# A change to a kernel

A Trainium2 kernel in raw Bass. Each change is traced through the code before it is run; then its result is given, and at the end why.

## The inputs

From the reference program:

~~~python
kernel_name = 'mk_flamingo_gated_d1_seqx_r4_7100e9'
~~~

The reference program's inputs, by name, type and shape:

~~~text
x: float32 [32, 112, 256]
ctx_1024: float32 [32, 375, 256]
g_xattn: float32 [1]
g_ffn: float32 [1]
L0_xattn_wq: float32 [256, 256]
L0_xattn_bq: float32 [256]
L0_xattn_wk: float32 [256, 256]
L0_xattn_bk: float32 [256]
L0_xattn_wv: float32 [256, 256]
L0_xattn_bv: float32 [256]
L0_xattn_wo: float32 [256, 256]
L0_xattn_bo: float32 [256]
L0_ffn_router_w: float32 [256, 8]
L0_ffn_w1: float32 [256, 1024]
L0_ffn_b1: float32 [1024]
L0_ffn_w2: float32 [1024, 256]
L0_ffn_b2: float32 [256]
~~~

## The kernel

This version passes the check below. Parts that the changes do not touch are left out, as marked.

~~~python
from contextlib import ExitStack
import concourse.bass as bass
from concourse import mybir
F32 = mybir.dt.float32
F32R = mybir.dt.float32r
ALU = mybir.AluOpType
ACT = mybir.ActivationFunctionType
AX = mybir.AxisListType
NB, SQ, D = 32, 112, 256
SK = 375
SKP = SK + 1
NH, DH = 16, 16
NPAIR = NH // 2
FF, NE = 1024, 8
GB = 2
NG = NB // GB
TOK = GB * SQ
DC = D // 128
FC = FF // 128
KC, KN = 3, SK // 3
SCALE = float(DH) ** -0.5
EPS = 1e-5
# ... lines 23 to 31 stand in the diff
        word, _, late = word.replace("-", "+-").partition("+")
        name, _, i = word.partition(".")
# ... lines 34 to 81 stand in the diff
    plan, last, kept = {}, 1, {}
    for k in range(FIRST, LAST + 1):
        for stage in order_of(k):
            op, i, late = stage
# ... lines 86 to 95 left out
BANKS = bank_plan()
class At:
    def __init__(self, it, k):
# ... lines 99 to 104 stand in the diff
        self.order = order_of(k)
        self.exists = not isinstance(it, int) or 0 <= k < NB
    def shift(self, d):
        return At(self.it, self.k + d)
    def count(self, per, off=0):
# ... lines 110 to 115 stand in the diff
    for s, v in waits:
        if past(v):
            engine.wait_ge(s, v)
            engine.sem_inc(passed, 1)
def build(nc, x, ctxT, g_xattn, g_ffn, wq, bq, wk, bk, wv, bv, wo, bo, wr, w1, b1, w2, b2, out):
    with ExitStack() as ctx:
        def sb(name, shape, dt=F32):
            return ctx.enter_context(nc.sbuf_tensor(name, shape, dt))
        def ps(name):
            return ctx.enter_context(nc.psum_tensor(name, [128, 512], F32))
        def sem(name):
            return ctx.enter_context(nc.semaphore(name))
# ... lines 128 to 134 stand in the diff
        W2 = [sb("W2_HI", [128, FC, D], F32R), sb("W2_LO", [128, FC, D], F32R)]
        BQ = sb("BQ", [128, DC])
# ... lines 137 to 140 left out
        B2 = sb("B2", [SQ, D])
        GATE = sb("GATE", [128, 2])
        TG = sb("TG", [128, 2])
        IDENT = sb("IDENT", [128, 128])
# ... lines 145 to 152 left out
        XN = sb("XN", [SQ, GB, D])
        XT = [sb("XT_HI", [128, DC, TOK], F32R), sb("XT_LO", [128, DC, TOK], F32R)]
        QHI = sb("QHI", [128, DC, TOK], F32R)
        QLO = sb("QLO", [128, DC, TOK], F32R)
        QS = sb("QS", [128, 2, 2, NPAIR, TOK], F32R)
# ... lines 158 to 164 stand in the diff
        PROBS = sb("PROBS", [128, KC * NH * SQ])
# ... lines 166 to 172 stand in the diff
        VE2 = sb("VE2", [SQ, GB])
        RSTD2 = sb("RSTD2", [SQ, GB])
        HG = sb("HG", [128, HR, TOK])
        HT = [sb("HT_HI", [128, FC, TOK], F32R), sb("HT_LO", [128, FC, TOK], F32R)]
# ... lines 177 to 184 left out
        WT = sb("WT", [SQ, GB])
        QD = nc.dram_tensor("q_parts", (2, 2, 64, DC * TOK), F32, kind="Internal").ap()
        S_BANK = [ps("S0"), ps("S1")]
        T_BANK = [ps("T0"), ps("T1")]
        P_BANK = [ps("P0"), ps("P1")]
        OT = ps("OT")
        TR = ps("TR")
        sp_passed = sem("sp_passed")
        dve_passed = sem("dve_passed")
        pool_passed = sem("pool_passed")
        wk_loaded = sem("wk_loaded")
# ... lines 196 to 201 stand in the diff
        wr_split = sem("wr_split")
        w_split = sem("w_split")
        bias_loaded = sem("bias_loaded")
        proj_loaded = sem("proj_loaded")
        rest_loaded = sem("rest_loaded")
# ... lines 207 to 228 left out
        xthi_done = sem("xthi_done")
        xtlo_done = sem("xtlo_done")
# ... lines 231 to 245 left out
        mt_ready = sem("mt_ready")
        mhi_done = sem("mhi_done")
        mlo_done = sem("mlo_done")
# ... lines 249 to 251 left out
        pv_done = sem("pv_done")
        au_done = sem("au_done")
        ot_turned = sem("ot_turned")
# ... lines 255 to 260 stand in the diff
        stats2_done = sem("stats2_done")
# ... lines 262 to 265 left out
        x2t_ready = sem("x2t_ready")
        x2thi_done = sem("x2thi_done")
        x2tlo_done = sem("x2tlo_done")
# ... lines 269 to 274 left out
        lg_ready = sem("lg_ready")
# ... lines 276 to 280 left out
        pr_done = sem("pr_done")
# ... lines 282 to 297 stand in the diff
        THIRD = NH * SQ
# ... lines 299 to 304 stand in the diff
            c = slice(2 * (i - 4), 2 * (i - 3))
            return (w2[c.start * 128:c.stop * 128].rearrange("(c p) n -> p c n", p=128),
                    W_IN.rearrange("p (c n) -> p c n", c=2), W2[0][:, c, :], W2[1][:, c, :])
        def head(h):
            return 2 * NPAIR // DC * (h // 2 % DC) + 2 * (h // 2 // DC) + h % 2
        def move_k(engine, b, high):
            for p in (0, 2, 1, 3):
                slots = KS[32 if high else 0:96 if high else 32, b.ring, DC * p:DC * (p + 1), :]
                part = (KHI if high else KLO)[32 * p:32 * p + 32, :, :].rearrange("p c n -> p (c n)").bitcast(F32)
                if high:
                    part = part.unsqueeze(1).to_broadcast([32, 2, DC * SKP])
                engine.dma_start(slots.rearrange("p c n -> p (c n)").bitcast(F32),
                                 part).then_inc(khi_moved if high else klo_moved, 16)
        SPLIT = {"wk": (WK_IN, WK, wk_loaded, wk_split), "wq": (WQ_IN, WQ, wq_loaded, wq_split),
# ... lines 319 to 325 left out
        def _(sp):
            def load(dst, src, loaded):
                sp.dma_start(dst, src).then_inc(loaded, 16)
# ... lines 329 to 336 left out
            def step(now):
                for op, i, late in now.order:
                    b = now.shift(-late)
                    nxt, nn, n4 = b.shift(1), b.shift(2), b.shift(4)
                    prv, ng, pg = b.shift(-1), b.shift(GB), b.shift(-LAG)
                    if op == "ld":
# ... lines 343 to 355 left out
                        if i == 6:
                            load(BV[:, :], bv.partition_broadcast(KN), proj_loaded)
                            for col, src in enumerate((g_xattn, g_ffn)):
                                load(GATE[:, col:col + 1], src.partition_broadcast(128), proj_loaded)
                        if i == 7:
                            load(X[:, 1, :, :], x[GB:2 * GB].rearrange("j q d -> q j d"), x_loaded[1])
                    if op == "lw":
# ... lines 363 to 379 stand in the diff
                        sp.dma_start(QS[96:97, prv.gpar, :, :, cols].bitcast(F32), MHI[:, :].bitcast(F32)).then_inc(m_loaded, 16)
                        held(sp, sp_passed, (mlo_done, prv.count(1, 1)))
                        sp.dma_start(QS[97:98, prv.gpar, :, :, cols].bitcast(F32), MLO[:, :].bitcast(F32)).then_inc(m_loaded, 16)
# ... lines 383 to 395 left out
                    if op == "cl" and n4.exists:
                        src = ctxT[n4.k:n4.k + 1].rearrange("o p (c n) -> (o p) c n", c=DC)
# ... lines 398 to 408 left out
                    if op == "xl" and b.exists and b.shift(2 * GB).exists:
                        src = x[at(b.group(GB, 2 * GB), GB)].rearrange("j q d -> q j d")
# ... lines 411 to 419 left out
        def _(pool):
# ... lines 421 to 426 left out
            def step(now):
                for op, i, late in now.order:
# ... lines 429 to 487 left out
                    if op == "l1" and ng.exists:
                        held(pool, pool_passed, (mv1_done, ng.group(GB, GB)))
                        if ng.k == 0:
                            pool.wait_ge(mhalf_done, 1)
                        rstd(MV1[:, :], VE1, RSTD1, ve1_done, rstd1_done, ng.group(1, 1))
# ... lines 493 to 506 stand in the diff
                        pool.tensor_tensor(X[:, nxt.gquad, :, :], X[:, nxt.gquad, :, :],
                                           BO[:, :].unsqueeze(1).to_broadcast([SQ, GB, D]), ALU.add).then_inc(xb_done, 1)
                        latest[0] = (xb_done, nxt.group(1, 1))
            run(pool, step)
        @block.scalar
        def _(act):
            def step(now):
                for stage in now.order:
                    op, i, late = stage
# ... lines 516 to 529 stand in the diff
                            act.wait_ge(st_ready, nn.count(12, -36))
                        act.wait_ge(khi_done if i == 0 else klo_done, nn.count(2, 2))
                        move_k(act, nn, i == 0)
                    if op == "cx":
                        act.wait_ge(ct_loaded, 16)
                        act.activation(CT[0][:, 0, :, 0:SK], CTRAW[:, :, :], ACT.Copy).then_inc(ct_hi_done, 1)
# ... lines 536 to 538 left out
                    if op == "mt" and prv.exists:
# ... lines 540 to 546 stand in the diff
                        act.wait_ge(k_ready, nn.count(2, i + 1))
                        if past(nn.count(64)):
                            act.wait_ge(khi_moved, nn.count(64))
                        act.activation(KHI[:, i, :], bank[:, 0:SKP], ACT.Identity,
# ... lines 551 to 559 stand in the diff
                        act.wait_ge(q_ready, ng.group(DC, i + 1))
                        if past(ng.group(32)):
                            act.wait_ge(qhi_stored, ng.group(32))
# ... lines 563 to 574 left out
                    if op == "au" and prv.exists:
                        act.wait_ge(pv_done, prv.count(4, 4))
                        if past(prv.count(1)):
                            act.wait_ge(ot_turned, prv.count(1))
                        act.activation(AU[:, :], OT[:, 0:4 * SQ], ACT.Copy).then_inc(au_done, 1)
                    if op == "n2" and pp2.exists:
# ... lines 581 to 591 stand in the diff
                            free = (i - HR) // 2 + 1
                            act.wait_ge(*((odd_split, free) if (i - HR) % 2 else (htlo_done, pg.group(FC, free))))
# ... lines 594 to 600 stand in the diff
                    if op == "rx" and pg.exists:
# ... lines 602 to 605 left out
        def _(dve):
            def step(now):
                for stage in now.order:
                    op, i, late = stage
# ... lines 610 to 616 stand in the diff
                    if op == "zq":
                        dve.memset(QS[:, 0, 1, :, :].bitcast(F32), 0.0).then_inc(qs_high_zeroed, 1)
                    if op == "zo":
                        dve.memset(OT[:, :], 0.0).then_inc(ot_zeroed, 1)
                    if op in SPLIT and op in LOW_ON_DVE:
                        raw_in, parts, _, split = SPLIT[op]
# ... lines 623 to 631 left out
                    if op == "wr":
# ... lines 633 to 635 left out
                        dve.tensor_tensor(WR2[:, :, 1, :], WR[:, :, :], WR2[:, :, 0, :].bitcast(F32),
                                          ALU.subtract).then_inc(wr_split, 1)
                    if op == "mt" and prv.exists:
# ... lines 639 to 645 stand in the diff
                        if i == 0 and past(b.count(1, -1)):
                            dve.wait_ge(mt_ready, b.count(1, -1))
# ... lines 648 to 659 left out
                    if op == "q" and ng.exists:
                        if ng.k == 0:
                            dve.wait_ge(bias_loaded, 32)
                        dve.wait_ge(qhi_done, ng.group(DC, i + 1))
                        if past(ng.group(32)):
                            dve.wait_ge(qlo_stored, ng.group(32))
                        dve.scalar_tensor_tensor(out=QLO[:, i, :], in0=bank[:, 0:TOK],
                                                 scalar=BQ[:, i:i + 1], in1=QHI[:, i, :].bitcast(F32),
# ... lines 668 to 676 stand in the diff
                        turned = TR[0:SQ, 0:512].rearrange("p (s j e) -> p s j e", s=4, j=4)
                        dve.wait_ge(ot_turned, pp2.count(1, 1))
                        dve.reciprocal(RINV[:, :, :], turned[:, :, :, DH]).then_inc(rinv_done, 1)
                        dve.wait_ge(rinv_done, pp2.count(1, 1))
                        if past(pp2.count(1)):
                            dve.wait_ge(an_turned, pp2.count(1))
# ... lines 683 to 688 stand in the diff
                        if pp2.j == 0 and past(pp2.group(16, -16)):
                            dve.wait_ge(out_stored, pp2.group(16, -16))
                        x1 = X1[:, pp2.gpar, pp2.j, :]
# ... lines 692 to 707 left out
                    if op == "xn" and ng.exists:
                        dve.wait_ge(rstd1_done, ng.group(1, 1))
                        for t in range(GB):
                            dve.tensor_scalar(XN[:, t, :], X[:, ng.gquad, t, :], MV1[:, t, 0:1], RSTD1[:, t:t + 1],
                                              ALU.subtract, ALU.mult).then_inc(xn_done, 1)
                    if op in ("xt", "x2t"):
# ... lines 714 to 720 stand in the diff
                        for t in range(GB):
                            dve.tensor_scalar(XN[:, t, :], X1[:, lg.gpar, t, :], MV2[:, lg.gpar, t, 0:1],
                                              RSTD2[:, t:t + 1], ALU.subtract, ALU.mult).then_inc(x2n_done, 1)
# ... lines 724 to 734 left out
                    if op == "rw" and pg.exists:
# ... lines 736 to 753 left out
                        if i == 5:
                            dve.wait_ge(zr_done, pg.group(4, 4))
                            dve.tensor_tensor(WN[:, :, :], PR[:, :, :],
                                              ZR[:, 3, :].unsqueeze(2).to_broadcast([SQ, GB, 2]),
                                              ALU.mult).then_inc(wn_done, 1)
                        if i == 6:
                            dve.wait_ge(wn_done, n)
                            dve.tensor_reduce(WS[:, :], WN[:, :, :], AX.X, ALU.add).then_inc(ws_done, 1)
# ... lines 762 to 775 stand in the diff
                            dve.wait_ge(dn_ready, pg.group(GB))
# ... lines 777 to 790 left out
        def _(pe):
            last = {0: [], 1: [], "TR": []}
            def take(bank, read_sem, value):
                for s, n in last[bank]:
                    pe.wait_ge(s, n)
                last[bank] = [(read_sem, value)]
            def exact(out, lhs, rhs, chunks=range(DC), first=0, last=DC - 1):
                for c in chunks:
                    for n, (a, w) in enumerate(((0, 0), (0, 1), (1, 0))):
                        mm = pe.matmul(out, lhs(a, c), rhs(w, c), start=(c == first and n == 0),
                                       stop=(c == last and n == 2))
                return mm
            def step(now):
                for stage in now.order:
                    op, i, late = stage
                    b = now.shift(-late)
                    nn, prv, pp2 = b.shift(2), b.shift(-1), b.shift(-2)
# ... lines 808 to 816 stand in the diff
                                pe.wait_ge(qs_low_zeroed, 1)
                                pe.wait_ge(qs_high_zeroed, 1)
                            if b.k == GB:
                                pe.wait_ge(qs_next_zeroed, 1)
# ... lines 821 to 826 stand in the diff
                                  KS[0:96, b.ring, i // 2, :], start=True, stop=True).then_inc(s_ready, 1)
                    if op == "st" and prv.exists:
                        pp, k = i // KC, i % KC
# ... lines 830 to 835 left out
                        for r in range(2):
                            pair = 2 * pp + r
                            mm = pe.matmul(T_BANK[i % 2][0:KN, r * 2 * SQ:(r + 1) * 2 * SQ],
# ... lines 839 to 842 left out
                    if op == "pv" and prv.exists:
# ... lines 844 to 850 left out
                        pe.wait_ge(exp_done, prv.count(12, KC * (i + 1)))
                        for k in range(KC):
# ... lines 853 to 859 stand in the diff
                        take("TR", an_done, pp2.count(1, 1))
                        pe.wait_ge(au_done, pp2.count(1, 1))
                        for s in range(4):
                            mm = pe.transpose(TR[0:SQ, s * 128:(s + 1) * 128], AU[:, s * SQ:(s + 1) * SQ],
# ... lines 864 to 873 stand in the diff
                    if op == "wo" and pp2.exists:
# ... lines 875 to 885 stand in the diff
                            pe.wait_ge(wk_split, 2)
                            pe.wait_ge(pads_zeroed, 2)
                        if i == 0:
                            pe.wait_ge(ct_lo_done, nn.count(1, 1))
                        exact(P_BANK[p][:, 0:SKP], lambda part, c: WK[part][:, c, i * 128:(i + 1) * 128],
                              lambda part, c: CT[part][:, nn.par, c, :]).then_inc(k_ready, 1)
                    if op == "v" and nn.exists:
# ... lines 893 to 895 left out
                        if i == 0:
                            pe.wait_ge(ct_lo_done, nn.count(1, 1))
# ... lines 898 to 910 stand in the diff
                        take(p, qlo_done, ng.group(DC, i + 1))
                        if b.k == -GB:
                            pe.wait_ge(wq_split, 2)
                        pe.wait_ge(xtlo_done, ng.group(1, 1))
# ... lines 915 to 931 stand in the diff
                    if op == "rt" and pg.exists:
                        take("TR", lg_done, pg.group(1, 1))
                        if pg.k == 0:
                            pe.wait_ge(wr_split, 2)
                        for t in range(GB):
                            for n, (kc, part) in enumerate((kc, part) for kc in range(DC) for part in XT):
                                mm = pe.matmul(TR[0:SQ, t * 2 * NE:(t + 1) * 2 * NE],
                                               part[:, kc, t * SQ:(t + 1) * SQ],
                                               WR2[:, kc, :, :].rearrange("p h e -> p (h e)"),
                                               start=(n == 0), stop=(n == 2 * DC - 1))
                        mm.then_inc(lg_ready, 1)
# ... lines 943 to 956 stand in the diff
                        mm = exact(P_BANK[p][0:SQ, 0:D], lambda part, c: HT[part][:, c, i * SQ:(i + 1) * SQ],
                                   lambda part, c: W2[part][:, c, :],
                                   range(0, FC // 2) if op == "dh" else range(FC // 2, FC), last=FC - 1)
# ... lines 960 to 998 left out
~~~

## The check

Each version is built for the chip and then run in the instruction-level simulator with its race detector on. The run must end, and the outputs must be finite and agree with the reference within bounds. A version can fail by a data race, a semaphore race, a deadlock, NaN or inf, wrong values, a read of memory that it has not written, or a refusal by the build. The simulator fills memory that was never written with NaN and refuses most reads of bytes that still belong to an earlier tile. The race detector takes semaphore waits and drains, with what follows from them, as order. Queue order serves between TensorE's matmuls and transposes, except in the row-tile case below; on another engine it does not order a compute instruction's write after an earlier compute instruction's read, whatever the distance. It also counts as data races, when nothing orders them, two engines on one PSUM bank and 32-partition quadrant, reads included; two matmuls from different row tiles of one tiling mode into one bank and quadrant; and two Pool instructions in which different Q7 cores both read or both write the same 16 partitions, the cores being counted from each operand's start partition. A wait on an engine's compute instruction covers its earlier compute instructions. Most reads of SBUF or PSUM bytes last written under another tensor's name are refused, padding included.

## Change 1, to the kernel above

~~~diff
--- before.py
+++ after.py
@@ -23,9 +23,11 @@
 LAG = 4
 LAST_PAIR = NB - GB
 RING = 4
+VRING = 3
 VW = DH + 1
 HR = 3
 W_PART = 512
+WO_PART = 2
 def stages(text):
     out = []
     for word in text.split():
@@ -34,48 +36,44 @@
         out.append((name, int(i or 0), int(late or 0)))
     return out
 ORDER = [stages(text) for text in (
-    """st.5+1 dh.0+2 s.11+1 n2+1 dn.0+2 st.6+1 wo+1 x2n+2 st.7+1 s.12+1 st.8+1 dh.1+2 st.9+1 dn.1+2 kd.0+1
-       x2t s.13+1 st.10+1 s.14+1 kd.1+1 ql+1 k.0 k.1 s.15+1 st.11+1 lo.0 rt pv.0+1 pv.1+1 xn rx rw.0 rw.1
-       pv.2+1 mt cl+1 pv.3+1 rw.2 rw.3 s.0 up.0 m s.1 up.1 s.2 up.2 lo.1 s.3 au+1 up.3 s.4 up.4 lo.2 s.5
-       kd.0 up.5 s.6 lo.3 lo.4 up.6 s.7 xl n1 ct s.8 up.7 s.9 v.2+1 ct-1 st.0 s.10 st.1 kd.1 s.11 rw.4 v.0
-       s.12 lo.5 xt s.13 v.1 cl st.2 s.14 st.3 v.2 lo.6 rw.5 st.4 s.15 ol+1 rw.6 q.0 st.5 s.0-1 st.6 q.1""",
-    """mt st.7+1 s.1 st.8+1 s.2 k.0 st.9+1 st.10+1 s.3 k.1 st.11+1 pv.0+1 pv.1+1 pv.2+1 l1-1 pv.3+1 m s.4
-       au+1 rw.7+1 s.5 st.0 v.0 n2+1 s.6 st.1 s.7 v.1 st.2 st.3 s.8 s.9 n1 wo+1 st.4 s.10 qs+1 lo.7+1 xb+2""")]
+    """n1+1 xt mt pv.0+1 pv.1+1 pv.2+1 pv.3+1 m au+1 n2+1 s.0 s.1 q.0 kd.0+1 kd.1+1 s.2 q.1 s.3 st.0 wo+1 s.4 st.1
+       dh.0+2 s.5 st.2 qs dn.0+2 x2n+2 s.6 st.3 xl dh.1+2 s.7 st.4 dn.1+2 ol+2 s.8 st.5 v.0+1 s.9 st.6 v.1+1
+       s.10 st.7 v.2+1 ct s.11 st.8 cl s.12 k.0 st.9 s.13 k.1 st.10 s.14 st.11 s.15""",
+    """n1+1 x2t+1 mt pv.0+1 pv.1+1 pv.2+1 pv.3+1 m au+1 n2+1 s.0 rt+1 s.1 ql kd.0+1 kd.1+1 up.0+1 lo.0+1 s.2 rx+1
+       up.1+1 lo.1+1 s.3 rw.0+1 up.2+1 lo.2+1 s.4 rw.1+1 wo+1 up.3+1 lo.3+1 s.5 rw.2+1 up.4+1 lo.4+1 s.6 rw.3+1
+       up.5+1 lo.5+1 s.7 rw.4+1 up.6+1 lo.6+1 s.8 rw.5+1 up.7+1 lo.7+1 s.9 rw.6+1 st.0 v.0+1 st.1 rw.7+1 l1-1
+       s.10 st.2 v.1+1 st.3 xn-1 s.11 st.4 v.2+1 ct st.5 cl s.12 st.6 xb+2 st.7 s.13 k.0 st.8 st.9 s.14 k.1
+       st.10 st.11 s.15""")]
 SPECIAL = {k: stages(text) for k, text in (
     (-3, """"""),
-    (-2, """zp zq zr ld.3 zi wk ld.2 zh cx wq l1 xn tg ld.1 wv k.0 k.1 xt ct v.0 bo ka.0 ld.0 l1-2 q.0 ld.5 q.1
-       xn-2 xt-2 ld.4 ld.6 v.1 w.0 v.2"""),
-    (-1, """k.0 l1-3 ct v.0 wl xn-3 lw.0 k.1 q.0-1"""),
-    (0, """s.0 s.1 cl+3 q.1 s.2 zy v.1+1 s.3 s.4 s.5 on+1 s.6 v.2+1 s.7 s.8 k.0 s.9 s.10 k.1 s.11 ld.7 qs+2 v.0
-       s.12 ct xl s.13 v.1 w.1 s.14 s.15 kd.1+2 ql+1 v.2 cl+2 s.0-1"""),
-    (1, """mt zo s.1 s.2 kd.0+2 v.0 zv s.3 s.4 v.1 kd.1+2 ct s.5 xt-1 s.6 st.0 xb+2 on+1 st.1 s.7 cl+2 wr k.0
-       st.2 s.8 qs+1 lw.1 s.9 st.3 k.1 st.4 kd.0+1 s.10 q.0-1 cl+1 st.5 s.11 m q.1-1 s.12 st.6 w.2 lw.2 pv.0
-       ct-1 s.13 st.7 s.14 st.8 s.15 v.2"""),
-    (2, """mt pv.1+1 on+1 s.0 s.1 pv.2+1 s.2 s.3 st.9+1 st.10+1 s.4 s.5 kd.1+2 ql+1 st.11+1 s.6 cl+1 st.0 s.7
-       st.1 s.8 st.2 s.9 pv.3+1 w.3 au+1 s.10 s.11 st.3 v.0 s.12 st.4 s.13 v.1 st.5 s.14 st.6 s.15 k.0 w.4
-       s.0-1"""),
-    (3, """mt kd.1+2 s.1 m+1 st.7+1 k.1+1 lw.3 st.8+1 v.2+1 st.9+1 kd.0+2 s.2 s.3 n1+1 xl+1 pv.0+1 st.10+1
-       st.11+1 s.4 pv.1+1 w.5 st.0 st.1 s.5 s.6 pv.2+1 pv.3+1 n2+1 ct au+1 lw.4 st.2 s.7 s.8 k.0 st.3 st.4
-       cl+1 on+1 n1 k.1 st.5 w.6 s.9 s.10 st.6 pv.0 qs+1 wo+1 s.11 n2 m lw.5 v.0 wo st.7 s.12 st.8 pv.1 s.13
-       st.9 x2n+1 v.1 s.14 kd.0+1 s.15 st.10 kd.1+1 lw.6 v.2 st.11 x2t-1 s.0-1 pv.2 pv.3 w.7"""),
-    (4, """mt lo.0 l1 s.1 up.0 s.2 up.1 rt lo.1 lo.2 ql+1 s.3 up.2 au+1 s.4 up.3 lo.3 up.4 s.5 s.6 k.0 lo.4 k.1
-       s.7 s.8 lw.7 kd.0+1 n1 up.5 up.6 ct s.9 up.7 kd.1+1 s.10 v.0 st.0 xn s.11 st.1 n2 s.12 v.1 st.2 lo.5
-       s.13 rx st.3 s.14 xt xb+3 st.4 xl pv.0 m s.15 st.5 st.6 s.0-1 q.0 q.1 lo.6"""),
-    (5, """mt cl+2 st.7+1 s.1 st.8+1 k.0 s.2 rw.0+1 lo.7+1 st.9+1 st.10+1 rw.1+1 l1-1 rw.2+1 rw.3+1 k.1 s.3 ct
-       st.11+1 kd.0+1 kd.1+1 cl+1 pv.1+1 pv.2+1 pv.3+1 s.4 au+1 v.2+1 s.5 st.0 st.1 s.6 v.0 m s.7 st.2 s.8
-       st.3 rw.4+1 wo+1 st.4 qs+1 n1 rw.5+1 rw.6+1 s.9 xb+2 v.1 rw.7+1 s.10"""),
-    (32, """st.5+1 s.11+1 n2+1 pv.0+1 st.6+1 s.12+1 st.7+1 s.13+1 wo+1 s.14+1 st.8+1 st.9+1 s.15+1 x2n+2 dh.0+2
-       mt pv.1+1 pv.2+1 x2t st.10+1 st.11+1 dn.0+2 rt st.0 st.1 rx dh.1+2 st.2 rw.0 rw.1 rw.2 rw.3 st.3 au+1
-       rw.4 pv.3+1 st.4 st.5 dn.1+2 st.6 rw.5 st.7 pv.0 rw.6 rw.7 lo.0 st.8 st.9 pv.1 st.10 st.11 n1 up.0
-       lo.1 up.1 m pv.2 ol+1 lo.2 pv.3 n2"""),
-    (33, """au+1 up.2+1 lo.3+1 up.3+1 lo.4+1 n1 up.4+1 lo.5+1 wo+1 n2 up.5+1 wo up.6+1 up.7+1 x2n+1 dh.0+1 ol
-       dh.1+1"""),
-    (34, """x2t dn.0+2 lo.6+2 rt dn.1+2 lo.7+2 rx rw.0 up.0 up.1 lo.0 rw.1 lo.1 lo.2 up.2 up.3 lo.3 rw.2 rw.3
-       rw.4 up.4 up.5 lo.4 lo.5 up.6 lo.6 ol-1 rw.5 rw.6 up.7 lo.7 dh.0 rw.7 dh.1 dn.0 dn.1"""),
+    (-2, """zp zq zr ld.3 zi wk ld.2 zh cx wq l1 xn tg ld.1 wv k.0 k.1 xt ct v.0 bo ka.0 ld.0 l1-2 q.0 ld.5 q.1 xn-2
+       ld.4 ld.6 v.1 w.0 v.2"""),
+    (-1, """k.0 ct v.0 wl lw.0 k.1 v.1 v.2"""),
+    (0, """s.0 s.1 cl+3 xt s.2 zy q.0 s.3 s.4 q.1 s.5 on+1 s.6 k.0 s.7 s.8 k.1 s.9 v.0 s.10 ld.7 qs+2 v.1 s.11 kd.1+2
+       ql+1 cl+2 kd.0+1 kd.1+1 ct xl s.12 w.1 s.13 v.2 lw.1 s.14 s.15"""),
+    (1, """mt m zo zv cl+2 kd.0+1 kd.1+1 s.0 s.1 qs s.2 s.3 l1-1 xn-1 ct cl+1 s.4 k.0 s.5 st.0 lw.2 on+1 wr s.6 st.1
+       k.1 st.2 s.7 st.3 st.4 s.8 st.5 w.2 s.9 st.6 lw.3 s.10 st.7 s.11 st.8 xb+2 s.12 st.9 s.13 cl st.10 s.14
+       st.11 s.15 ql"""),
+    (2, """n1+1 xt mt pv.0+1 pv.1+1 pv.2+1 pv.3+1 m au+1 n2+1 s.0 s.1 q.0 kd.0+1 kd.1+1 s.2 q.1 s.3 on+1 st.0 wo+1 s.4
+       st.1 dh.0+2 s.5 w.3 st.2 qs dn.0+2 x2n+2 s.6 lw.4 st.3 xl dh.1+2 s.7 st.4 dn.1+2 ol+2 s.8 st.5 v.0+1 s.9
+       w.4 st.6 v.1+1 s.10 lw.5 st.7 v.2+1 ct s.11 st.8 cl s.12 k.0 st.9 s.13 k.1 st.10 s.14 st.11 s.15"""),
+    (3, """n1+1 x2t+1 mt pv.0+1 pv.1+1 pv.2+1 pv.3+1 m au+1 n2+1 s.0 rt+1 s.1 ql kd.0+1 kd.1+1 up.0+1 lo.0+1 s.2 rx+1
+       up.1+1 lo.1+1 s.3 on+1 rw.0+1 up.2+1 lo.2+1 s.4 rw.1+1 wo+1 up.3+1 lo.3+1 s.5 w.5 rw.2+1 up.4+1 lo.4+1
+       s.6 lw.6 rw.3+1 up.5+1 lo.5+1 s.7 rw.4+1 up.6+1 lo.6+1 s.8 rw.5+1 up.7+1 lo.7+1 s.9 w.6 rw.6+1 st.0 v.0+1
+       st.1 rw.7+1 l1-1 s.10 lw.7 st.2 v.1+1 st.3 xn-1 s.11 st.4 v.2+1 ct st.5 cl s.12 st.6 xb+2 st.7 s.13 k.0
+       st.8 st.9 s.14 k.1 st.10 st.11 s.15"""),
+    (4, """n1+1 xt mt pv.0+1 pv.1+1 pv.2+1 pv.3+1 m au+1 n2+1 s.0 s.1 q.0 kd.0+1 kd.1+1 s.2 q.1 s.3 st.0 wo+1 s.4 st.1
+       dh.0+2 s.5 w.7 st.2 qs dn.0+2 x2n+2 s.6 lw.8 st.3 xl dh.1+2 s.7 st.4 dn.1+2 ol+2 s.8 st.5 v.0+1 s.9 w.8
+       st.6 v.1+1 s.10 st.7 v.2+1 ct s.11 st.8 cl s.12 k.0 st.9 s.13 k.1 st.10 s.14 st.11 s.15"""),
+    (33, """pv.0+1 pv.1+1 pv.2+1 pv.3+1 au+1 x2t+1 n1+1 n2+1 rt+1 up.0+1 lo.0+1 wo+1 n1 rx+1 up.1+1 lo.1+1 rw.0+1 up.2+1
+       lo.2+1 rw.1+1 n2 up.3+1 lo.3+1 rw.2+1 wo up.4+1 lo.4+1 rw.3+1 up.5+1 lo.5+1 x2n+1 rw.4+1 up.6+1 lo.6+1
+       rw.5+1 up.7+1 lo.7+1 rw.6+1 rw.7+1"""),
+    (34, """dh.0+2 dn.0+2 x2t rt rx dh.1+2 dn.1+2 ol+2 rw.0 up.0 up.1 lo.0 rw.1 lo.1 lo.2 up.2 up.3 lo.3 rw.2 rw.3 rw.4
+       up.4 up.5 lo.4 lo.5 up.6 lo.6 rw.5 rw.6 up.7 lo.7 dh.0 rw.7 dh.1 dn.0 dn.1 ol"""),
     (35, """"""),
 )}
 FIRST, LAST = -3, NB + LAG - 1
-BATCH = {"k": 2, "v": 2, "q": GB, "wo": -2, "up": -LAG, "dh": -LAG, "dn": -LAG}
+BATCH = {"k": 2, "v": 2, "q": GB, "xt": GB, "n2": -2, "wo": -2, "x2t": -LAG, "up": -LAG, "dh": -LAG, "dn": -LAG}
 def order_of(k):
     return SPECIAL.get(k, ORDER[k % GB])
 def bank_plan():
@@ -99,6 +97,7 @@
         self.it, self.k = it, k
         self.j = k % GB
         self.ring = k % RING
+        self.vring = k % VRING
         self.par = k % 2
         self.gpar = (k // GB) % 2
         self.gquad = (k // GB) % 4
@@ -110,6 +109,8 @@
         return self.it * (8 * per) + self.k * per + off
     def group(self, per=1, off=0):
         return self.it * (8 // GB * per) + (self.k // GB) * per + off
+def ROUTED(pg):
+    return pg.shift(-GB)
 def past(value):
     return not isinstance(value, int) or value > 0
 def held(engine, passed, *waits):
@@ -128,7 +129,7 @@
         WQ = [sb("WQ_HI", [128, DC, D], F32R), sb("WQ_LO", [128, DC, D], F32R)]
         WK = [sb("WK_HI", [128, DC, D], F32R), sb("WK_LO", [128, DC, D], F32R)]
         WV = [sb("WV_HI", [128, DC, D], F32R), sb("WV_LO", [128, DC, D], F32R)]
-        WO = sb("WO", [128, DC, D])
+        WO = [sb("WO_HI", [128, DC, D], F32R), sb("WO_LO", [128, DC, D], F32R)]
         WR = sb("WR", [128, DC, NE])
         WR2 = sb("WR2", [128, DC, 2, NE], F32R)
         W1 = [sb("W1_HI", [128, DC, FF], F32R), sb("W1_LO", [128, DC, FF], F32R)]
@@ -158,7 +159,7 @@
         KHI = sb("KHI", [128, DC, SKP], F32R)
         KLO = sb("KLO", [128, DC, SKP], F32R)
         KS = sb("KS", [128, RING, NPAIR, SKP], F32R)
-        VA = sb("VA", [KN, RING, KC, NH, VW])
+        VA = sb("VA", [KN, VRING, KC, NH, VW])
         NEGM = sb("NEGM", [SQ, 2, NH])
         MHI = sb("MHI", [NH, SQ], F32R)
         MLO = sb("MLO", [NH, SQ], F32R)
@@ -166,7 +167,7 @@
         AU = sb("AU", [128, 4 * SQ])
         RINV = sb("RINV", [SQ, 4, 4])
         AN = sb("AN", [SQ, 4, 4, DH])
-        ANT = sb("ANT", [128, DC, SQ])
+        ANT = [sb("ANT_HI", [128, DC, SQ], F32R), sb("ANT_LO", [128, DC, SQ], F32R)]
         X1 = sb("X1", [SQ, 2, GB, D])
         BST2 = sb("BST2", [SQ, GB, 6])
         MV2 = sb("MV2", [SQ, 2, GB, 2])
@@ -196,6 +197,7 @@
         wv_loaded = sem("wv_loaded")
         wq_loaded = sem("wq_loaded")
         w_loaded = sem("w_loaded")
+        wo_loaded = sem("wo_loaded")
         wk_split = sem("wk_split")
         wv_split = sem("wv_split")
         wq_split = sem("wq_split")
@@ -255,6 +257,7 @@
         rinv_done = sem("rinv_done")
         an_done = sem("an_done")
         an_turned = sem("an_turned")
+        anthi_done = sem("anthi_done")
         ant_done = sem("ant_done")
         wo_ready = sem("wo_ready")
         x1_done = sem("x1_done")
@@ -282,16 +285,15 @@
         wn_done = sem("wn_done")
         ws_done = sem("ws_done")
         wt_done = sem("wt_done")
-        b2w_done = sem("b2w_done")
         x1b_done = sem("x1b_done")
         dn_ready = sem("dn_ready")
         y_done = sem("y_done")
         out_stored = sem("out_stored")
         QS_LOADS = 3 * 2
         N_PROJ = 1 + 2
-        N_REST = 1 + 2 + 1 + 4
-        TURNED = TR[:, 0:DC * TOK].rearrange("p (c n) -> p c n", c=DC)
-        B2W = XN[:, 0, :]
+        N_REST = 1 + 2 + 1
+        TURNED = [bank[:, 0:DC * TOK].rearrange("p (c n) -> p c n", c=DC) for bank in P_BANK]
+        MT = S_BANK[1][0:NH, SKP + 8:SKP + 8 + SQ]
         PT = PROBS[:, :].rearrange("p (k n) -> p k n", k=KC)
         def raw(first, chunks, width):
             return PROBS[:, first:first + chunks * width].rearrange("p (c n) -> p c n", c=chunks)
@@ -299,6 +301,9 @@
         WK_IN, WV_IN, WQ_IN = raw(0, DC, D), raw(THIRD, DC, D), raw(2 * THIRD, DC, D)
         W_IN = HG[:, :, :].rearrange("p r n -> p (r n)")[:, 0:W_PART]
         def w_part(i):
+            if i == WO_PART:
+                return None, W_IN.rearrange("p (c n) -> p c n", c=DC), WO[0][:, :, :], WO[1][:, :, :]
+            i -= i > WO_PART
             if i < 4:
                 c, n = i % 2, slice(W_PART * (i // 2), W_PART * (i // 2 + 1))
                 return w1[c * 128:(c + 1) * 128, n], W_IN, W1[0][:, c, n], W1[1][:, c, n]
@@ -363,17 +368,19 @@
                         src, raw_in, _, _ = w_part(i)
                         if i:
                             sp.wait_ge(w_split, 2 * i)
-                        load(raw_in, src, w_loaded)
+                        if i == WO_PART:
+                            for r in range(2):
+                                for c in range(DC):
+                                    load(raw_in[64 * r + 32 * c:64 * r + 32 * c + 32, :, :],
+                                         wo[128 * c + 32 * r:128 * c + 32 * r + 96].rearrange(
+                                             "(k r) n -> r k n", r=32)[:, 0:3:2, :], wo_loaded)
+                        else:
+                            load(raw_in, src, w_loaded)
                     if op == "wl":
                         load(B1[:, :], b1, rest_loaded)
                         load(BO[:, :], bo.partition_broadcast(SQ), rest_loaded)
                         load(B2[:, :], b2.partition_broadcast(SQ), rest_loaded)
                         load(WR[:, :, :], wr.rearrange("(c p) n -> p c n", p=128), rest_loaded)
-                        for i in range(2):
-                            for c in range(DC):
-                                load(WO[64 * i + 32 * c:64 * i + 32 * c + 32, :, :],
-                                     wo[128 * c + 32 * i:128 * c + 32 * i + 96].rearrange("(k r) n -> r k n", r=32)[:, 0:3:2, :],
-                                     rest_loaded)
                     if op == "m" and prv.exists:
                         cols = slice(prv.j * SQ, (prv.j + 1) * SQ)
                         held(sp, sp_passed, (mhi_done, prv.count(1, 1)))
@@ -493,14 +500,6 @@
                     if op == "x2n" and lg.exists:
                         held(pool, pool_passed, (mv2_done, lg.group(GB, GB)))
                         rstd(MV2[:, lg.gpar], VE2, RSTD2, ve2_done, rstd2_done, lg.group(1, 1))
-                    if op == "rw" and i == 7 and pg.exists and pg.k != LAST_PAIR:
-                        for t in range(GB):
-                            held(pool, pool_passed, (wt_done, pg.group(1, 1)), (x1b_done, pg.group(GB, t)))
-                            pool.tensor_scalar(B2W, B2[:, :], WT[:, t:t + 1], None, ALU.mult).then_inc(b2w_done, 1)
-                            pool.wait_ge(b2w_done, pg.group(GB, t + 1))
-                            pool.tensor_tensor(X1[:, pg.gpar, t, :], X1[:, pg.gpar, t, :], B2W,
-                                               ALU.add).then_inc(x1b_done, 1)
-                        latest[0] = (x1b_done, pg.group(GB, GB))
                     if op == "xb" and b.shift(1).exists:
                         nxt = b.shift(1)
                         held(pool, pool_passed, (xn_done, nxt.group(GB, GB)))
@@ -516,14 +515,18 @@
                     b = now.shift(-late)
                     nn, prv, pp2 = b.shift(2), b.shift(-1), b.shift(-2)
                     ng, pg = b.shift(GB), b.shift(-LAG)
-                    bank = P_BANK[BANKS.get((now.k, stage), 0)]
+                    p = BANKS.get((now.k, stage), 0)
+                    bank = P_BANK[p]
                     if op in SPLIT:
                         raw_in, parts, loaded, split = SPLIT[op]
                         act.wait_ge(loaded, 16)
                         act.activation(parts[0][:, :, :], raw_in, ACT.Copy).then_inc(split, 1)
                     if op == "w":
                         _, raw_in, high, _ = w_part(i)
-                        act.wait_ge(w_loaded, 16 * (i + 1))
+                        if i == WO_PART:
+                            act.wait_ge(wo_loaded, 64)
+                        else:
+                            act.wait_ge(w_loaded, 16 * (i + (i < WO_PART)))
                         act.activation(high, raw_in, ACT.Copy).then_inc(w_split, 1)
                     if op == "ka" and nn.exists:
                         if past(nn.count(12, -36)):
@@ -540,7 +543,7 @@
                         act.wait_ge(mt_ready, prv.count(1, 1))
                         if past(prv.count(32)):
                             act.wait_ge(m_loaded, prv.count(32))
-                        act.activation(MHI[:, :], TR[0:NH, 0:SQ], ACT.Copy).then_inc(mhi_done, 1)
+                        act.activation(MHI[:, :], MT, ACT.Copy).then_inc(mhi_done, 1)
                     if op == "k" and nn.exists:
                         if nn.k == 0:
                             act.wait_ge(bias_loaded, 32)
@@ -551,9 +554,9 @@
                                        bias=BK[:, i:i + 1]).then_inc(khi_done, 1)
                     if op == "xt" and ng.exists:
                         act.wait_ge(xt_ready, ng.group(1, 1))
-                        if pg.exists:
-                            act.wait_ge(lg_ready, pg.group(1, 1))
-                        act.activation(XT[0][:, :, :], TURNED, ACT.Copy).then_inc(xthi_done, 1)
+                        if ROUTED(pg).exists:
+                            act.wait_ge(lg_ready, ROUTED(pg).group(1, 1))
+                        act.activation(XT[0][:, :, :], TURNED[p], ACT.Copy).then_inc(xthi_done, 1)
                     if op == "q" and ng.exists:
                         if ng.k == 0:
                             act.wait_ge(bias_loaded, 32)
@@ -581,11 +584,11 @@
                         act.wait_ge(an_turned, pp2.count(1, 1))
                         if past(pp2.count(1)):
                             act.wait_ge(wo_ready, pp2.count(1))
-                        act.activation(ANT[:, :, :], TR[:, 0:DC * SQ].rearrange("p (c q) -> p c q", c=DC),
-                                       ACT.Copy).then_inc(ant_done, 1)
+                        act.activation(ANT[0][:, :, :], bank[:, 0:DC * SQ].rearrange("p (c q) -> p c q", c=DC),
+                                       ACT.Copy).then_inc(anthi_done, 1)
                     if op == "x2t" and pg.exists:
                         act.wait_ge(x2t_ready, pg.group(1, 1))
-                        act.activation(XT[0][:, :, :], TURNED, ACT.Copy).then_inc(x2thi_done, 1)
+                        act.activation(XT[0][:, :, :], TURNED[p], ACT.Copy).then_inc(x2thi_done, 1)
                     if op == "up" and pg.exists:
                         act.wait_ge(up_ready, pg.group(FC, i + 1))
                         if pg.k == LAST_PAIR and i >= HR:
@@ -594,7 +597,7 @@
                         elif past(pg.group(FC, i + 1 - HR)):
                             act.wait_ge(htlo_done, pg.group(FC, i + 1 - HR))
                         if pg.k == 0 and i == 0:
-                            act.wait_ge(w_split, 16)
+                            act.wait_ge(w_split, 18)
                             act.wait_ge(rest_loaded, 16 * N_REST)
                         act.activation(HG[:, i % HR, :], bank[:, 0:TOK], ACT.Gelu_apprx_tanh,
                                        bias=B1[:, i:i + 1]).then_inc(gelu_done, 1)
@@ -610,7 +613,8 @@
                     b = now.shift(-late)
                     nn, prv, pp2 = b.shift(2), b.shift(-1), b.shift(-2)
                     ng, lg, pg = b.shift(GB), b.shift(-GB), b.shift(-LAG)
-                    bank = P_BANK[BANKS.get((now.k, stage), 0)]
+                    p = BANKS.get((now.k, stage), 0)
+                    bank = P_BANK[p]
                     if op == "zp":
                         for part in CT:
                             dve.memset(part[:, :, :, SK:SKP].bitcast(F32), 0.0).then_inc(pads_zeroed, 1)
@@ -639,7 +643,7 @@
                         dve.wait_ge(mhi_done, prv.count(1, 1))
                         if past(prv.count(32)):
                             dve.wait_ge(m_loaded, prv.count(32))
-                        dve.tensor_tensor(MLO[:, :], TR[0:NH, 0:SQ], MHI[:, :].bitcast(F32),
+                        dve.tensor_tensor(MLO[:, :], MT, MHI[:, :].bitcast(F32),
                                           ALU.subtract).then_inc(mlo_done, 1)
                     if op == "s" and b.exists:
                         dve.wait_ge(s_ready, b.count(16, i + 1))
@@ -668,9 +672,9 @@
                                                  op0=ALU.add, op1=ALU.subtract).then_inc(qlo_done, 1)
                     if op == "v" and nn.exists:
                         dve.wait_ge(v_ready, nn.count(3, i + 1))
-                        if i == 0 and past(nn.count(4, -12)):
-                            dve.wait_ge(pv_done, nn.count(4, -12))
-                        dve.tensor_tensor(VA[:, nn.ring, i, :, 0:DH],
+                        if i == 0 and past(nn.count(4, -8)):
+                            dve.wait_ge(pv_done, nn.count(4, -8))
+                        dve.tensor_tensor(VA[:, nn.vring, i, :, 0:DH],
                                           bank[0:KN, 0:D].rearrange("p (h d) -> p h d", h=NH),
                                           BV[:, :].rearrange("p (h d) -> p h d", h=NH), ALU.add).then_inc(v_done, 1)
                     if op == "n1" and pp2.exists:
@@ -683,6 +687,10 @@
                         dve.tensor_tensor(AN[:, :, :, :], turned[:, :, :, 0:DH],
                                           RINV[:, :, :].unsqueeze(3).to_broadcast([SQ, 4, 4, DH]),
                                           ALU.mult).then_inc(an_done, 1)
+                    if op == "n2" and pp2.exists:
+                        dve.wait_ge(anthi_done, pp2.count(1, 1))
+                        dve.tensor_tensor(ANT[1][:, :, :], bank[:, 0:DC * SQ].rearrange("p (c q) -> p c q", c=DC),
+                                          ANT[0][:, :, :].bitcast(F32), ALU.subtract).then_inc(ant_done, 1)
                     if op == "wo" and pp2.exists:
                         dve.wait_ge(wo_ready, pp2.count(1, 1))
                         dve.wait_ge(xb_done, pp2.group(1, 1))
@@ -714,7 +722,7 @@
                         g, ready, done = (ng, xthi_done, xtlo_done) if op == "xt" else (pg, x2thi_done, x2tlo_done)
                         if g.exists:
                             dve.wait_ge(ready, g.group(1, 1))
-                            dve.tensor_tensor(XT[1][:, :, :], TURNED, XT[0][:, :, :].bitcast(F32),
+                            dve.tensor_tensor(XT[1][:, :, :], TURNED[p], XT[0][:, :, :].bitcast(F32),
                                               ALU.subtract).then_inc(done, 1)
                     if op == "x2n" and lg.exists:
                         dve.wait_ge(rstd2_done, lg.group(1, 1))
@@ -762,14 +770,13 @@
                         if i == 7:
                             dve.wait_ge(ws_done, n)
                             if past(pg.group(GB)):
-                                dve.wait_ge(x1b_done, pg.group(GB))
+                                dve.wait_ge(y_done, pg.group(GB))
                             dve.tensor_scalar(WT[:, :], WS[:, :], TG[0:SQ, 1:2], None, ALU.mult).then_inc(wt_done, 1)
-                            if pg.k == LAST_PAIR:
-                                dve.wait_ge(wt_done, n)
-                                for t in range(GB):
-                                    rows = X1[:, pg.gpar, t, :]
-                                    dve.scalar_tensor_tensor(out=rows, in0=B2[:, :], scalar=WT[:, t:t + 1], in1=rows,
-                                                             op0=ALU.mult, op1=ALU.add).then_inc(x1b_done, 1)
+                            dve.wait_ge(wt_done, n)
+                            for t in range(GB):
+                                rows = X1[:, pg.gpar, t, :]
+                                dve.scalar_tensor_tensor(out=rows, in0=B2[:, :], scalar=WT[:, t:t + 1], in1=rows,
+                                                         op0=ALU.mult, op1=ALU.add).then_inc(x1b_done, 1)
                     if op == "lo" and pg.k == LAST_PAIR and i % 2:
                         n = i // 2 + 1
                         if i == 1:
@@ -808,9 +815,10 @@
                     ng, pg = b.shift(GB), b.shift(-LAG)
                     p = BANKS.get((now.k, stage), 0)
                     if op == "mt" and prv.exists:
-                        take("TR", mlo_done, prv.count(1, 1))
+                        if past(prv.count(1)):
+                            pe.wait_ge(mlo_done, prv.count(1))
                         pe.wait_ge(max_done, prv.count(16, 16))
-                        pe.transpose(TR[0:NH, 0:SQ], NEGM[:, prv.par, :], IDENT[0:SQ, 0:SQ]).then_inc(mt_ready, 1)
+                        pe.transpose(MT, NEGM[:, prv.par, :], IDENT[0:SQ, 0:SQ]).then_inc(mt_ready, 1)
                     if op == "s" and b.exists:
                         if i == 0:
                             if b.k == 0:
@@ -821,6 +829,8 @@
                             pe.wait_ge(khi_moved, b.count(64, 64))
                             pe.wait_ge(klo_moved, b.count(64, 64))
                             pe.wait_ge(qs_loaded, b.group(QS_LOADS * 16, QS_LOADS * 16))
+                        if i == 1 and past(b.count(1)):
+                            pe.wait_ge(mlo_done, b.count(1))
                         if past(b.count(16, i - 1)):
                             pe.wait_ge(max_done, b.count(16, i - 1))
                         pe.matmul(S_BANK[i % 2][0:SQ, 0:SKP], QS[0:96, b.gpar, i % 2, i // 2, b.j * SQ:(b.j + 1) * SQ],
@@ -853,7 +863,7 @@
                             for j in range(4):
                                 h = 4 * i + j
                                 mm = pe.matmul(OT[32 * j:32 * j + VW, i * SQ:(i + 1) * SQ],
-                                               VA[:, prv.ring, k, head(h), :], PT[0:KN, k, h * SQ:(h + 1) * SQ],
+                                               VA[:, prv.vring, k, head(h), :], PT[0:KN, k, h * SQ:(h + 1) * SQ],
                                                start=(k == 0), stop=(k == KC - 1))
                         mm.then_inc(pv_done, 1)
                     if op == "n1" and pp2.exists:
@@ -864,10 +874,10 @@
                                               IDENT[:, :])
                         mm.then_inc(ot_turned, 1)
                     if op == "n2" and pp2.exists:
-                        take("TR", ant_done, pp2.count(1, 1))
+                        take(p, ant_done, pp2.count(1, 1))
                         pe.wait_ge(an_done, pp2.count(1, 1))
                         for c in range(DC):
-                            mm = pe.transpose(TR[:, c * SQ:(c + 1) * SQ],
+                            mm = pe.transpose(P_BANK[p][:, c * SQ:(c + 1) * SQ],
                                               AN[:, 2 * c:2 * c + 2, :, :].rearrange("p s j d -> p (s j d)"),
                                               IDENT[0:SQ, 0:SQ])
                         mm.then_inc(an_turned, 1)
@@ -875,11 +885,9 @@
                         take(p, x1_done, pp2.count(1, 1))
                         pe.wait_ge(ant_done, pp2.count(1, 1))
                         if pp2.k == 0:
-                            pe.wait_ge(rest_loaded, 16 * N_REST)
-                        for c in range(DC):
-                            mm = pe.matmul(P_BANK[p][0:SQ, 0:D], ANT[:, c, :], WO[:, c, :],
-                                           start=(c == 0), stop=(c == DC - 1))
-                        mm.then_inc(wo_ready, 1)
+                            pe.wait_ge(w_split, 2 * WO_PART + 2)
+                        exact(P_BANK[p][0:SQ, 0:D], lambda part, c: ANT[part][:, c, :],
+                              lambda part, c: WO[part][:, c, :]).then_inc(wo_ready, 1)
                     if op == "k" and nn.exists:
                         take(p, klo_done, nn.count(2, i + 1))
                         if nn.k == 0:
@@ -898,13 +906,13 @@
                         exact(P_BANK[p][0:KN, 0:D], lambda part, c: CT[part][:, nn.par, c, i * KN:(i + 1) * KN],
                               lambda part, c: WV[part][:, c, :]).then_inc(v_ready, 1)
                     if op == "xt" and ng.exists:
-                        take("TR", xtlo_done, ng.group(1, 1))
+                        take(p, xtlo_done, ng.group(1, 1))
                         if ng.k == 0:
                             pe.wait_ge(ident_done, 2)
                         pe.wait_ge(xn_done, ng.group(GB, GB))
                         for c in range(DC):
                             for t in range(GB):
-                                mm = pe.transpose(TR[:, c * TOK + t * SQ:c * TOK + (t + 1) * SQ],
+                                mm = pe.transpose(P_BANK[p][:, c * TOK + t * SQ:c * TOK + (t + 1) * SQ],
                                                   XN[:, t, c * 128:(c + 1) * 128], IDENT[0:SQ, 0:SQ])
                         mm.then_inc(xt_ready, 1)
                     if op == "q" and ng.exists:
@@ -915,17 +923,17 @@
                         exact(P_BANK[p][:, 0:TOK], lambda part, c: WQ[part][:, c, i * 128:(i + 1) * 128],
                               lambda part, c: XT[part][:, c, :]).then_inc(q_ready, 1)
                     if op == "x2t" and pg.exists:
-                        take("TR", x2tlo_done, pg.group(1, 1))
+                        take(p, x2tlo_done, pg.group(1, 1))
                         pe.wait_ge(x2n_done, pg.group(GB, GB))
                         for c in range(DC):
                             for t in range(GB):
-                                mm = pe.transpose(TR[:, c * TOK + t * SQ:c * TOK + (t + 1) * SQ],
+                                mm = pe.transpose(P_BANK[p][:, c * TOK + t * SQ:c * TOK + (t + 1) * SQ],
                                                   XN[:, t, c * 128:(c + 1) * 128], IDENT[0:SQ, 0:SQ])
                         mm.then_inc(x2t_ready, 1)
                     if op == "up" and pg.exists:
                         take(p, gelu_done, pg.group(FC, i + 1))
                         if pg.k == 0 and i in (0, FC // 2):
-                            pe.wait_ge(w_split, 4 if i == 0 else 8)
+                            pe.wait_ge(w_split, 4 if i == 0 else 10)
                         pe.wait_ge(x2tlo_done, pg.group(1, 1))
                         exact(P_BANK[p][:, 0:TOK], lambda part, c: W1[part][:, c, i * 128:(i + 1) * 128],
                               lambda part, c: XT[part][:, c, :]).then_inc(up_ready, 1)
@@ -943,14 +951,14 @@
                     if op in ("dh", "dn") and pg.exists:
                         if op == "dh":
                             if pg.k == 0 and i == 0:
-                                pe.wait_ge(w_split, 12)
+                                pe.wait_ge(w_split, 14)
                             take(p, y_done, pg.group(GB, i + 1))
                             if pg.k == LAST_PAIR:
                                 pe.wait_ge(odd_split, FC // 4)
                             pe.wait_ge(htlo_done, pg.group(FC, FC // 4 if pg.k == LAST_PAIR else FC // 2))
                         else:
                             if pg.k == 0 and i == 0:
-                                pe.wait_ge(w_split, 16)
+                                pe.wait_ge(w_split, 18)
                             if pg.k == LAST_PAIR:
                                 pe.wait_ge(odd_split, FC // 2)
                             pe.wait_ge(htlo_done, pg.group(FC, FC // 2 if pg.k == LAST_PAIR else FC))
~~~

### Trace

1. The hunks, in order.
 - Constants: `VRING = 3` and `WO_PART = 2` are added. ORDER and the SPECIAL lists for -2 to 4, 33 and 34 are rewritten, and SPECIAL 5 and 32 are dropped. BATCH gains xt, n2 and x2t.
 - `At.vring` and `ROUTED` are added. WO and ANT become HI/LO F32R pairs, and VA shrinks to three slots.
 - Semaphores `wo_loaded` and `anthi_done` are new, and `b2w_done` goes. N_REST falls to 4. TURNED moves to the P banks and MT moves to S1, columns 384:496.
 - SP: `lw` loads WO as part 2. Pool: the B2W block is removed.
 - ACT and DVE: the `w`, `mt`, `xt`, `n2`, `x2t`, `up`, `v` and `rw.7` operands and waits change.
 - PE: mt, s.1, pv, n2, wo, xt, x2t and the `w_split` thresholds change.

2. Weight parts. The order is w1 parts 0 and 1, WO 2, w1 parts 3 and 4, W2 parts 5 to 8. `w_loaded` is awaited at 16, 32, then 48 for i=3 (`16 * (i + (i < WO_PART))`), up to 128 for i=8. Eight loads use that semaphore, so it fits. WO has four DMAs of 16, which gives 64. The thresholds 4, 10, 14 and 18 equal twice the parts required. The destinations `64*r + 32*c` cover 128 partitions. N_REST matches B1, BO, B2 and WR.

3. MT in S1. Columns 384:496 fit in 512. PE writes after `max_done` reaches 16 for the batch, so no DVE read of S1 is open. ACT reads MT, then DVE reads it after `mhi_done`. The next PE write to S1 is s.1, and `if i == 1 and past(b.count(1)): pe.wait_ge(mlo_done, b.count(1))` holds it. The bank is free of conflict.

4. ANT. ACT writes HI after `wo_ready` for earlier batches. DVE writes LO after `anthi_done`. PE `wo` waits `ant_done`, and the P bank is released by `ant_done`, which follows both reads. WO parts are complete at `w_split` 6. This is ordered.

5. VA with three slots. At step k, v+1 writes batch k+1 and pv+1 reads batch k-2, the same slot. `pv_done >= nn.count(4, -8)` = 4(k-1) covers batches up to k-2. Would a hardware loop of eight steps break k % 3? `src = ctxT[n4.k:n4.k + 1]` takes a Python index, which points to full unrolling. The driver lines are left out, so no finding rests here.

6. XT and XN. xt at step 6 waits `lg_ready` for `ROUTED(pg)` = group 0, whose rt runs at step 5. In steps 1 to 32 XN is written by xn-1 in odd steps and x2n+2 in even ones, each after DVE's previous transposed read. In 33, au+1 (batch 31) waits `ot_turned` 31 while n1+1 (batch 30) stands later. PE reaches n1(30) without needing ACT past au, so that closes too. In step 1, `qs` has b=1 and ng=3, and group(…) floors it to group 1, as the even index would.

7. Startup of the context loads. Which batch does `ct` at step k handle? PE `k` waits `ct_lo_done, nn.count(1, 1)`. At step -1 the text is "k.0 ct", and k.0 there is batch 1, needing 2. At step 0, k.0 (batch 2) stands before ct and needs 3. ACT's own k.0 waits `k_ready`, so those conversions must precede it on ACT: cx makes batch 0, ct at -2 batch 1, ct at -1 batch 2. Hence ct at 0 is batch 3. The ct body itself is left out, but the printed waits leave no other numbering.

8. Which loads feed them? `cl` loads `n4 = b.shift(4)`. In step 0, cl+3 has b=-3 and loads batch 1, and cl+2 has b=-2 and loads batch 2. There is no further cl in -2, -1 or 0. Batch 3 comes from cl+2 in step 1 (b=-1, n4=3).

9. Is SP free to reach that cl+2? New step 1 begins "mt m zo zv cl+2 kd.0+1". SP's `m` has prv=0 and runs `held(sp, sp_passed, (mhi_done, prv.count(1, 1)))`, so it waits for `mhi_done` 1. In the old step 1, "cl+2" and "cl+1" both stood before "m", so the load of batch 3 was issued without that wait.

10. Who raises `mhi_done` to 1? ACT does, in op mt of step 1: `act.activation(MHI[:, :], MT, ACT.Copy)`. ACT runs its stages in order and has ct of step 0 ahead of it ("kd.1+1 ct xl s.12"). That ct converts batch 3 and needs its data loaded. ACT is therefore waiting for the load, the load sits behind SP's m, and m waits for ACT. The cycle has three links: ACT ct@0 → SP cl+2@1 → SP m@1 → ACT mt@1.

11. Could anything break it? The batch 0 load from `ld` is the `ct_loaded` 16 that cx awaits, and cl+3 fetches batch 1 itself, so no early bulk load is visible. SP's other step 0 work is reachable: cl+2 (batch 2) stands before kd.0+1, so ACT passes ct@-1 and k@0. PE finishes s.15 and the mt transpose, yet only ACT raises `mhi_done`. Nothing else increments it.

12. Later steps. In steady state ct at k converts k+3 and cl then loads k+4, so m at k+1 finds ACT unblocked. Only the first steps are one load behind.

13. Weighing. The arithmetic, bank moves and split thresholds hold. The SP order in step 1 places m ahead of the batch 3 load that ACT needs before it can feed m, on every schedule. The left-out ct lines are the remaining doubt, along with the unseen driver for VRING. The forecast is a deadlock at startup.

Verdict before the run: it deadlocks (chance of passing: 27 in 100).

### Result

The version failed with a data race.

~~~text
RaceCondition: Single-core race (core 0)
READ(XT_HI) without proper synchronization with prior op WRITE(XT_HI) which is Activation instruction #102, but this READ is only synchronized with Activation instructions through #101.
Prior Instruction I-2637 : ACT Activation wait:S[x2t_ready]>=1 out=[dt.float32r@XT_HI_set:[[448, 128], [1, 448]]] in=[dt.float32@P0_set:[[512, 128], [1, 448]], 0, 1, 0] func=ActivationFunctionType.Copy  update:S[x2thi_done]++1
Current Instruction I-8657 :  PE Matmult wait:S[wr_split]>=2 out=[dt.float32@TR_set:[[512, 112], [1, 16]]] in=[dt.float32r@WR2_set:[[32, 128], [1, 16]], dt.float32r@XT_HI_set:[[448, 128], [1, 112]]] start_tensor_calc=True stop_tensor_calc=False tile_size=(128, 128) tile_position=(0, 0) 
~~~

## Trying a fix

PE's first `rt` matmul (I-8657) reads XT_HI while ordered only through ACT instruction #101; the write is #102, ACT's `x2t` copy I-2637, which waits `x2t_ready>=1`. PE waits `wr_split>=2`, about WR2 alone. Before the change `x2t` ran `take("TR", x2tlo_done, ...)`, so the next `take("TR", ...)`, in `rt` or in an op before it, made PE wait for `x2tlo_done`. Now `x2t` takes P bank p, and `rt` inherits only the last TR reader, such as `an_done`. In step 5 `rt+1` also precedes `up.0+1`, whose wait would have served. A repair must supply both XT halves. DVE raises `x2tlo_done` after waiting for `x2thi_done`, so one wait in `rt` does that wherever the bank lies. `q`, `up` and `wo` already name their operand's semaphore.

~~~diff
--- before.py
+++ after.py
@@ -940,4 +940,5 @@
                     if op == "rt" and pg.exists:
                         take("TR", lg_done, pg.group(1, 1))
+                        pe.wait_ge(x2tlo_done, pg.group(1, 1))
                         if pg.k == 0:
                             pe.wait_ge(wr_split, 2)
~~~

`x2tlo_done` rises once per group, so `pg.group(1, 1)` covers the group being routed, both halves included. No cycle follows: ACT and DVE both have `x2t` before the work that needs `lg_ready`, and PE issues the transposes earlier. The run reached step 5, which speaks against the startup deadlock. A second fault may remain in left-out lines, such as DVE's reads of B2 or `x1b_done`, now used for every group, or in the tail lists. Chance of passing: 77 in 100.

The patched version passed the check.

The pass confirms that the missing wait was the fault and that no other shows in these step lists; the patched version was not run on a chip. The patch cures it: `rt` reads both XT parts, so the wait adds no surplus order and gives up no part of the change. One correction to the forecast: `x1b_done` is not newly "used for every group". Pool raised it for every group but `LAST_PAIR` before; what is new is that DVE raises it for all. Nor are those lines left out: the diff prints the DVE operation that reads B2 and raises `x1b_done`.

## Why change 1 failed

The rule that decides the case is that a read on one engine of what another engine wrote needs semaphore order. The Trainium skill's architecture overview calls unsynchronised access to the same memory a real hazard.

Before the change the TR bank supplied it. Any TR user between `x2t` and `rt` would itself have waited for `x2tlo_done`, so `rt` was covered either way. A chip could route on stale or partly written XT (not run).

The trace in hindsight. Step 6 went wrong. It checked XT against overwriting, through `lg_ready` for `ROUTED(pg)`, but never asked what lets `rt` read the new contents. It placed that `rt` at step 5, yet did not list its waits: `take("TR", lg_done, ...)` and `wr_split`. Following `last["TR"]` from the old `x2t` to the new one would have shown the order lost.

Step 13 then said that the bank moves hold, which is false for the move of TURNED. The cycle that step 10 closed and steps 11 to 13 kept is false too; the load order of step 8 and the SP wait of step 9 are as printed. Steps 7 and 10 put the context conversion `ct` on ACT, but the printed ACT line is for `cx` only, and no printed line puts `ct` there, so the link from ACT's `ct` of step 0 to its `mt` of step 1 has no support. The patched version keeps the same step lists and adds one PE wait. An added wait cannot break a cycle of waits, so the deadlock was not there in the failing version either.

To carry over. When a PSUM tile moves to another bank, list each wait that the old bank's reuse supplied through `take`, and check that every later reader, on another engine, of the SBUF data evacuated from that tile is still ordered after its writers, by its own wait or by what an earlier one implies.
